# First version of a hand-synchronised Bass kernel: a graph-attention layer fused with a mean-aggregation layer, one adjacency read, five engines

A Trainium2 kernel in raw Bass, reviewed for correctness before it was run.

## The reference

~~~python
import numpy as np
import jax
import jax.numpy as jnp
def _softmax(x, axis=-1):
    return jax.nn.softmax(x, axis=axis)
def _gelu(x):
    return jax.nn.gelu(x, approximate=True)
def _silu(x):
    return jax.nn.silu(x)
def _sigmoid(x):
    return jax.nn.sigmoid(x)
def _layernorm(x, axis=-1, eps=1e-05):
    m = jnp.mean(x, axis=axis, keepdims=True)
    v = jnp.var(x, axis=axis, keepdims=True)
    return (x - m) / jnp.sqrt(v + eps)
def _scatter_add(tgt, idx, src, axis=0):
    return tgt.at[idx].add(src)
def _segment_sum(src, seg, n):
    return jax.ops.segment_sum(src, seg, n)
kernel_name = 'mk_adj_preln_d2_adj_r2_6acee7'
def setup_inputs(seed: int=0):
    np.random.seed(seed)
    _w = jnp.asarray
    def _rec_inputs():
        import jax
        import jax.numpy as jnp
        _gk = jax.random.key(seed)
        x = -0.006082 + 1.001 * jax.random.normal(jax.random.fold_in(_gk, 1), (8192, 64), jnp.float32)
        _a = jax.random.bernoulli(jax.random.fold_in(_gk, 2), 0.00195312, (8192, 8192))
        adj = _a.astype(jnp.int32)
        return (x, adj)
    x, adj = _rec_inputs()
    def _L0_gnn_setup():
        import jax, jax.numpy as jnp
        import numpy as np
        ALPHA = 0.2
        NEG_INF = -9000000000000000.0
        key = jax.random.key(seed)
        k1, k2, k3, k4 = jax.random.split(key, 4)
        N, F_IN, F_OUT = (512, 64, 64)
        h = jax.random.normal(k1, (N, F_IN), dtype=jnp.float32)
        adj = jax.random.randint(k2, (N, N), 0, 2, dtype=jnp.int32)
        lim_W = 1.414 * np.sqrt(6.0 / (F_IN + F_OUT))
        W = jax.random.uniform(k3, (F_IN, F_OUT), minval=-lim_W, maxval=lim_W, dtype=jnp.float32)
        lim_a = 1.414 * np.sqrt(6.0 / (2 * F_OUT + 1))
        a = jax.random.uniform(k4, (2 * F_OUT, 1), minval=-lim_a, maxval=lim_a, dtype=jnp.float32)
        return {'h': h, 'adj': adj, 'W': W, 'a': a}
    _L0_gnn_all = _L0_gnn_setup()
    _L0_gnn_in = {k: v for k, v in _L0_gnn_all.items() if k in ('W', 'a')}
    del _L0_gnn_all
    def _L1_gnn_setup():
        import jax, jax.numpy as jnp
        import numpy as np
        N = 8192
        D = 64
        key = jax.random.key(seed)
        k1, k2, k3 = jax.random.split(key, 3)
        x = jax.random.normal(k1, (N, D), dtype=jnp.float32)
        adj_mat = jax.random.randint(k2, (N, N), 0, 2, dtype=jnp.int32)
        U = jax.random.normal(k3, (D, D), dtype=jnp.float32)
        return {'x': x, 'adj_mat': adj_mat, 'U': U}
    _L1_gnn_all = _L1_gnn_setup()
    _L1_gnn_in = {k: v for k, v in _L1_gnn_all.items() if k in ('U',)}
    del _L1_gnn_all
    return {'x': x, 'adj': adj, 'L0_gnn_W': _L0_gnn_in['W'], 'L0_gnn_a': _L0_gnn_in['a'], 'L1_gnn_U': _L1_gnn_in['U']}
def reference(x, adj, L0_gnn_W, L0_gnn_a, L1_gnn_U):
    import jax
    import jax.numpy as jnp
    def _L0_gnn_ref(h, adj, W, a):
        import jax, jax.numpy as jnp
        import numpy as np
        ALPHA = 0.2
        NEG_INF = -9000000000000000.0
        F_OUT = W.shape[1]
        Wh = h @ W
        a1, a2 = (a[:F_OUT, 0], a[F_OUT:, 0])
        e = (Wh @ a1)[:, None] + (Wh @ a2)[None, :]
        e = jax.nn.leaky_relu(e, negative_slope=ALPHA)
        scores = jnp.where(adj > 0, e, jnp.float32(NEG_INF))
        attention = jax.nn.softmax(scores, axis=1)
        h_prime = attention @ Wh
        return jax.nn.elu(h_prime)
    def _L1_gnn_ref(x, adj_mat, U):
        import jax, jax.numpy as jnp
        import numpy as np
        N = 8192
        D = 64
        a = adj_mat.astype(x.dtype)
        deg = a.sum(axis=0)
        agg = jnp.einsum('ji,jd->id', a, x)
        out = jax.nn.relu(agg @ U.T / deg[:, None])
        return out
    h = jnp.maximum(_layernorm(x, axis=-1), 0.0)
    x = x + _L0_gnn_ref(h, adj, L0_gnn_W, L0_gnn_a)
    h = jnp.maximum(_layernorm(x, axis=-1), 0.0)
    x = x + _L1_gnn_ref(h, adj, L1_gnn_U)
    return x
_drawn_inputs = setup_inputs
def setup_inputs(seed=0):
    import zlib
    import numpy as np
    out = dict(_drawn_inputs(seed))
    spreads = {}
    factors = {}
    for name, (base, spread) in spreads.items():
        noise = np.random.default_rng([zlib.crc32(name.encode()), seed]).standard_normal(out[name].shape)
        drawn = base * np.exp(spread * noise) if base else spread * noise
        out[name] = jnp.asarray(drawn.astype(out[name].dtype))
    for name, factor in factors.items():
        out[name] = (out[name] * factor).astype(out[name].dtype)
    return out
~~~

## The kernel

A first version; none has passed the check yet.

The kernel computes both graph layers while reading the 8192 × 8192 adjacency once, cast to fp8 into a ring of twelve row-block slots. Attention avoids per-edge exponentials by splitting the leaky ReLU into two masks, with factored weights in `V` as fp16 high and low parts. The second layer's column sums run 26 units behind on the same ring slots and accumulate into `acc`. A setup phase borrows ring slots 4 to 10 for layer norm, `W`, `hT`, `Wh` and the score vectors before the steady loop begins.

~~~python
from contextlib import ExitStack
import concourse.bass as bass
from concourse import mybir
P = 128
N = 8192
D = 64
NB = N // P
B = 4
NS = NB // B
UNIT = 2048
UB = N // UNIT
UT = UNIT // P
NU = NB * UB
US = B * UB
SLOTS = 12
BODY = SLOTS * UB
LAG = US + 10
NL = NU + LAG
DX = D + 1
VW = 2 * DX
GT = 2
HW = D + 1 + D
GW = GT * HW
STAGE = 4
EPS = 1e-5
SLOPE = 0.2
LOW = 2.0 ** 11
VMAX = 2.0 ** 14
HSCALE = 2.0 ** 11
ONE8 = 56.0
F32 = mybir.dt.float32
F16 = mybir.dt.float16
BF16 = mybir.dt.bfloat16
F8 = mybir.dt.float8e4
U8 = mybir.dt.uint8
ALU = mybir.AluOpType
ACT = mybir.ActivationFunctionType
AX = mybir.AxisListType
def build(nc, x, adj, W, a, U, x1_dram, out):
    with ExitStack() as ctx:
        signals = {}
        def sb(name, shape, dt):
            return ctx.enter_context(nc.sbuf_tensor(name, shape, dt))
        def sem(name):
            if name not in signals:
                signals[name] = ctx.enter_context(nc.semaphore(name))
            return signals[name]
        ring = sb("adj_ring", [P, SLOTS * N], F8)
        tb = sb("t_rows", [P, N], F32)
        V = sb("V", [P, NB, 2 * VW], F16)
        acc = sb("sums", [P, NB, DX], F32)
        Q = sb("coded", [P, 2, UNIT], BF16)
        M = sb("masks", [P, 2, 2, UNIT], BF16)
        stage = sb("stage", [P, STAGE, GT, HW], F32)
        att = sb("att", [P, B, 2, VW], F32)
        h2 = sb("h2", [P, 3, B, HW], F16)
        xb = sb("xb", [P, B, D], F32)
        p0 = sb("p0", [P, B, DX], F32)
        p1 = sb("p1", [P, B, D], F32)
        p2 = sb("p2", [P, B, D], F32)
        small = sb("small", [P, 12, B], F32)
        ns = sb("neg_s", [P, NB], F32)
        alpha = sb("alpha", [P, NB], F32)
        beta = sb("beta", [P, NB], F32)
        ident = sb("ident", [P, P], BF16)
        identf = sb("identf", [P, P], F32)
        UTr = sb("UT", [D, D], F32)
        meanW = sb("mean_Wh", [P, D], F32)
        cst = sb("consts", [P, 16], F32)
        m56, neg_T, neg_T2, g_inv, g_max = (cst[:, i:i + 1] for i in range(5))
        stat, glob = cst[:, 8:12], cst[:, 12:16]
        def over(start, parts, *shape):
            size = 4
            for n in shape:
                size *= n
            flat = ring[0:parts, start:start + size].bitcast(F32)
            if len(shape) == 2:
                flat = flat.rearrange("p (a b) -> p a b", a=shape[0])
            if len(shape) == 3:
                flat = flat.rearrange("p (a b c) -> p a b c", a=shape[0], b=shape[1])
            return flat
        xs = over(4 * N, P, NB, D)
        vt = over(4 * N, P, 2, UT, DX)
        sq = over(6 * N, P, NB, D)
        hT = over(6 * N, P, NB // 2, P)
        Wh = over(8 * N, P, NB, D + 2)
        at = 8 * N + 4 * NB * (D + 2)
        e1, e2, z, v0, v1, v2, v3, colsum = (over(at + 256 * i, P, NB) for i in range(8))
        at += 8 * 256
        Wr, Wx = over(at, D, D), over(at + 256, P, D + 2)
        WT2, Ur = over(at + 576, D, P), over(at + 1088, D, D)
        a12, dg, stT = over(at + 1600, D, 2), over(at + 1608, 4, 4), over(at + 1624, 4, 1)
        wa2, ones = over(at + 1664, P, P), over(at + 2176, P, P)
        x1s = over(4 * N, P, NB, D)
        outs = over(6 * N, P, NB, D)
        aggT = over(8 * N, D, 2, 1024)
        rdeg, rzero = over(9 * N, P, NB), over(9 * N + 256, P, NB)
        psT = ctx.enter_context(nc.psum_tensor("psT", [P, 4, 512], F32))
        psA = ctx.enter_context(nc.psum_tensor("psA", [P, 2, 512], F32))
        psL = ctx.enter_context(nc.psum_tensor("psL", [P, 2, 512], F32))
        pT = [psT[:, 2 * i:2 * i + 2, :].rearrange("p b n -> p (b n)").bitcast(BF16) for i in range(2)]
        q_ready, t_ready = sem("q_ready"), sem("t_ready")
        m1_ready, m2_ready = sem("m1_ready"), sem("m2_ready")
        l1_done, att_ready = sem("l1_done"), sem("att_ready")
        l2_done, stage_ready = sem("l2_done"), sem("stage_ready")
        added = sem("added")
        landed = [sem(f"adj_landed{i}") for i in range(SLOTS)]
        def after(eng, signal, count):
            if not isinstance(count, int) or count > 0:
                eng.wait_ge(signal, count)
        def place(lap, r):
            lap, r = lap + r // BODY, r % BODY
            return lap, r, lap * BODY + r, lap * SLOTS + r // UB, lap * (BODY // US) + r // US
        def columns(v, lo, hi, width):
            return v[:, lo:hi].unsqueeze(2).broadcast_to([P, hi - lo, width])
        def groups(k, n):
            return [(g, slice(n // k * g, n // k * (g + 1))) for g in range(k)]
        block = ctx.enter_context(nc.Block())
        @block.sync
        def _(sp):
            sp.dma_start(xs, x.rearrange("(b p) d -> p b d", p=P)).then_inc(sem("x_landed"), 16)
            sp.dma_start(Wr, W).then_inc(sem("w_landed"), 16)
            sp.dma_start(Wx[0:D, 0:D], W).then_inc(sem("w_landed"), 16)
            sp.dma_start(Wx[D:P, 0:D], W).then_inc(sem("w_landed"), 16)
            with nc.allow_non_contiguous_dma(reason="128 numbers"):
                sp.dma_start(a12, a.rearrange("(t f) o -> f (t o)", t=2)).then_inc(sem("w_landed"), 16)
            sp.dma_start(Ur, U).then_inc(sem("u_landed"), 16)
            xv = x.rearrange("(s b p) d -> p s b d", p=P, b=B)
            x1v = x1_dram.rearrange("(s b p) d -> p s b d", p=P, b=B)
            for s in range(NS):
                if s:
                    sp.wait_ge(sem("p_xc"), s)
                    sp.wait_ge(sem("x1_stored"), 16 * s)
                sp.dma_start(xb[:], xv[:, s]).then_inc(sem("xb_landed"), 16)
                sp.wait_ge(sem("p_x1"), s + 1)
                sp.dma_start(x1v[:, s], xb[:]).then_inc(sem("x1_stored"), 16)
            sp.wait_ge(sem("x1_stored"), 16 * NS)
            sp.wait_ge(l2_done, 2 * US * (NS - 1))
            sp.dma_start(x1s, x1_dram.rearrange("(b p) d -> p b d", p=P)).then_inc(sem("x1_back"), 16)
            ov = out.rearrange("(f b p) d -> p f b d", p=P, b=8)
            for f in range(8):
                sp.wait_ge(sem("f_out"), f + 1)
                sp.dma_start(ov[:, f], outs[:, 8 * f:8 * f + 8, :]).then_inc(sem("out_stored"), 16)
            sp.wait_ge(sem("out_stored"), 16 * 8)
        @block.gpsimd
        def _(pool):
            def load(n):
                slot = n % SLOTS
                pool.dma_start(ring[:, slot * N:(slot + 1) * N], adj[n * P:(n + 1) * P, :],
                               max_dma_last_dim=8192).then_inc(landed[slot], 16)
            load(0)
            pool.memset(ident[:], 0.0).then_inc(sem("i_zero"), 1)
            pool.memset(identf[:], 0.0).then_inc(sem("i_zero"), 1)
            pool.wait_ge(sem("i_zero"), 2)
            for m in (ident, identf):
                pool.affine_select(out=m[:], in_=m[:], compare_op=ALU.not_equal, fill=1.0, base=0,
                                   pattern=[[-1, P]], channel_multiplier=1).then_inc(sem("i_ident"), 1)
            for n in range(1, B):
                load(n)
            pool.memset(acc[:], 0.0).then_inc(added, 1)
            pool.memset(h2[:], HSCALE).then_inc(sem("i_h2"), 1)
            pool.wait_ge(sem("i_done_dve"), 1)
            pool.wait_ge(sem("i_done_act"), 1)
            for n in range(B, SLOTS):
                load(n)
            def add(j):
                for g in (2 * j, 2 * j + 1):
                    ct = GT * (g % (NB // GT))
                    st = stage[:, g % STAGE]
                    pool.wait_ge(stage_ready, g + 1)
                    pool.wait_ge(added, 1 + 2 * max(0, g - NB // GT + 1))
                    pool.tensor_tensor(acc[:, ct:ct + GT, :], acc[:, ct:ct + GT, :], st[:, :, 0:DX],
                                       ALU.add).then_inc(added, 1)
                    pool.wait_ge(added, 1 + 2 * g + 1)
                    pool.tensor_tensor(acc[:, ct:ct + GT, 0:D], acc[:, ct:ct + GT, 0:D], st[:, :, DX:HW],
                                       ALU.add).then_inc(added, 1)
            flag, den, den_g, mean, var, n1, n2, rstd, recip, total, lnv, r0 = (small[:, i, :] for i in range(12))
            def over_d(v):
                return v.unsqueeze(2).broadcast_to([P, B, D])
            def post(s, k):
                def need(name):
                    pool.wait_ge(sem(name), s + 1)
                def tt(out_, in0, in1, op, name):
                    pool.tensor_tensor(out_, in0, in1, op).then_inc(sem(name), 1)
                def ts(out_, in_, c0, c1, op0, op1, name):
                    if c1 is None:
                        pool.tensor_scalar(out_, in_, c0, None, op0).then_inc(sem(name), 1)
                    else:
                        pool.tensor_scalar(out_, in_, c0, c1, op0, op1).then_inc(sem(name), 1)
                if k == 0:
                    pool.wait_ge(att_ready, 2 * B * (s + 1))
                    tt(att[:, :, 0, :], att[:, :, 0, :], att[:, :, 1, :], ALU.add, "p_w")
                    need("p_w")
                    ts(att[:, :, 1, 0:DX], att[:, :, 0, DX:VW], 1 / LOW, None, ALU.mult, None, "p_lo")
                    need("p_lo")
                    tt(p0[:], att[:, :, 0, 0:DX], att[:, :, 1, 0:DX], ALU.add, "p_v")
                if k == 1:
                    need("p_v")
                    ts(flag, p0[:, :, D], 0.0, None, ALU.is_equal, None, "p_flag")
                    need("p_flag")
                    tt(den, p0[:, :, D], flag, ALU.add, "p_den")
                    need("p_den")
                    ts(den_g, den, g_inv, None, ALU.mult, None, "p_den_g")
                    tt(p1[:], meanW[:].unsqueeze(1).broadcast_to([P, B, D]), over_d(flag), ALU.mult, "p_nf")
                    need("p_nf")
                    tt(p1[:], p1[:], p0[:, :, 0:D], ALU.add, "p_num")
                if k == 2:
                    need("p_num")
                    need("d_recip")
                    tt(p1[:], p1[:], over_d(recip), ALU.mult, "p_hp")
                    need("p_hp")
                    ts(p2[:], p1[:], 0.0, None, ALU.min, None, "p_mn")
                    need("p_mn")
                    ts(p1[:], p1[:], 0.0, -1.0, ALU.max, ALU.add, "p_mx")
                if k == 3:
                    need("p_mx")
                    need("a_exp")
                    tt(p1[:], p1[:], p2[:], ALU.add, "p_elu")
                    need("p_elu")
                    pool.wait_ge(sem("xb_landed"), 16 * (s + 1))
                    tt(xb[:], xb[:], p1[:], ALU.add, "p_x1")
                if k == 5:
                    need("d_sum")
                    ts(mean, total, 1 / D, None, ALU.mult, None, "p_mean")
                    need("p_mean")
                    tt(p1[:], xb[:], over_d(mean), ALU.subtract, "p_xc")
                if k == 7:
                    need("d_sumsq")
                    ts(var, total, 1 / D, EPS, ALU.mult, ALU.add, "p_var")
                    ts(p1[:], p1[:], 0.0, HSCALE, ALU.max, ALU.mult, "p_relu")
                if k == 8:
                    need("a_r0")
                    tt(n1, r0, r0, ALU.mult, "p_n1")
                    need("p_n1")
                    tt(n2, n1, var, ALU.mult, "p_n2")
                    need("p_n2")
                    ts(n1, n2, -0.5, 1.5, ALU.mult, ALU.add, "p_n3")
                    need("p_n3")
                    tt(rstd, r0, n1, ALU.mult, "p_rstd")
                    need("p_rstd")
                    need("p_relu")
                    tt(p1[:], p1[:], over_d(rstd), ALU.mult, "p_h")
                    need("p_h")
                    pool.wait_ge(sem("i_h2"), 1)
                    if s >= 3:
                        pool.wait_ge(l2_done, 2 * US * (s - 2))
                    pool.tensor_copy(h2[:, s % 3, :, 0:D], p1[:]).then_inc(sem("p_hi"), 1)
                    need("p_hi")
                    tt(h2[:, s % 3, :, DX:HW], p1[:], h2[:, s % 3, :, 0:D], ALU.subtract, "h2_ready")
            for u in range(US, NL + 2):
                j = u - LAG - 2
                if 0 <= j < NU:
                    add(j)
                s, k = divmod(u - US - 1, US)
                if 0 <= s < NS:
                    post(s, k)
                if j >= 0 and j % US == US - 1 and B * (j // US) + SLOTS < NB:
                    pool.wait_ge(l2_done, 2 * US * (j // US + 1))
                    for n in range(B * (j // US) + SLOTS, B * (j // US) + SLOTS + B):
                        load(n)
        @block.vector
        def _(dve):
            def need(name, count=1):
                dve.wait_ge(sem(name), count)
            dve.memset(m56, -ONE8).then_inc(sem("i_m56"), 1)
            dve.memset(ones, 1.0).then_inc(sem("i_ones"), 1)
            need("x_landed", 16)
            for g, bl in groups(4, NB):
                dve.tensor_reduce(v0[:, bl], xs[:, bl, :], AX.X, ALU.add).then_inc(sem("i_sum"), 1)
                need("i_sum", g + 1)
                dve.tensor_scalar(v1[:, bl], v0[:, bl], 1 / D, None, ALU.mult).then_inc(sem("i_mean"), 1)
                need("i_mean", g + 1)
                dve.tensor_tensor(xs[:, bl, :], xs[:, bl, :], columns(v1, bl.start, bl.stop, D),
                                  ALU.subtract).then_inc(sem("i_xc"), 1)
            for g, bl in groups(4, NB):
                need("i_sq", g + 1)
                dve.tensor_reduce(v2[:, bl], sq[:, bl, :], AX.X, ALU.add).then_inc(sem("i_sumsq"), 1)
            need("i_sumsq", 4)
            dve.tensor_scalar(v2, v2, 1 / D, EPS, ALU.mult, ALU.add).then_inc(sem("i_var"), 1)
            need("i_r0")
            dve.tensor_tensor(v0, v3, v3, ALU.mult).then_inc(sem("i_newton"), 1)
            need("i_newton", 1)
            dve.tensor_tensor(v1, v0, v2, ALU.mult).then_inc(sem("i_newton"), 1)
            need("i_newton", 2)
            dve.tensor_scalar(v0, v1, -0.5, 1.5, ALU.mult, ALU.add).then_inc(sem("i_newton"), 1)
            need("i_newton", 3)
            dve.tensor_tensor(v1, v0, v3, ALU.mult).then_inc(sem("i_newton"), 1)
            need("i_newton", 4)
            for g, bl in groups(4, NB):
                dve.scalar_tensor_tensor(out=xs[:, bl, :], in0=xs[:, bl, :], scalar=0.0,
                                         in1=columns(v1, bl.start, bl.stop, D), op0=ALU.max,
                                         op1=ALU.mult).then_inc(sem("i_h"), 1)
            need("i_ps_WT")
            dve.tensor_copy(WT2[:, 0:D], psA[0:D, 0, 0:D]).then_inc(sem("i_WT"), 1)
            dve.tensor_copy(WT2[:, D:P], psA[0:D, 0, 0:D]).then_inc(sem("i_WT"), 1)
            need("i_ps_UT")
            dve.tensor_copy(UTr[:], psL[0:D, 0, 0:D]).then_inc(sem("i_UT"), 1)
            need("i_ps_Wa")
            dve.tensor_copy(Wx[:, D:D + 2], psA[:, 1, 0:2]).then_inc(sem("i_Wa"), 1)
            need("i_Wa")
            need("i_ones")
            dve.tensor_scalar(wa2, ones, Wx[:, D + 1:D + 2], None, ALU.mult).then_inc(sem("i_wa2"), 1)
            for g in range(0, 8, 2):
                need("i_ps_hT", g + 1)
                dve.tensor_copy(hT[:, 4 * g:4 * g + 4, :].rearrange("p b n -> p (b n)"),
                                psT[:, g % 4, :]).then_inc(sem("i_hT_even"), 1)
            for g in range(0, 16, 2):
                need("i_ps_Wh", g + 1)
                dve.tensor_copy(Wh[:, 4 * g:4 * g + 4, :].rearrange("p b n -> p (b n)"),
                                psA[:, 0, 0:4 * (D + 2)]).then_inc(sem("i_Wh_even"), 1)
            need("i_Wh_even", 8)
            need("i_Wh_odd", 8)
            dve.tensor_reduce(stat[:, 0:1], Wh[:, :, D + 1], AX.X, ALU.max).then_inc(sem("i_stat"), 1)
            dve.tensor_reduce(stat[:, 1:2], Wh[:, :, 0:D], AX.XY, ALU.max,
                              apply_absolute_value=True).then_inc(sem("i_stat"), 1)
            dve.tensor_scalar(ns[:], Wh[:, :, D], -1.0, None, ALU.mult).then_inc(sem("i_neg_s"), 1)
            need("i_ps_stat")
            dve.tensor_reduce(stT[0:2], psL[0:2, 1, 0:P], AX.X, ALU.max).then_inc(sem("i_stT"), 1)
            need("i_stT")
            need("i_ident", 2)
            dve.tensor_scalar(dg[0:2, 0:2], identf[0:2, 0:2], stT[0:2], None, ALU.mult).then_inc(sem("i_dg"), 1)
            need("i_ps_glob")
            dve.tensor_copy(glob[:, 0:2], psL[:, 1, 0:2]).then_inc(sem("i_glob"), 1)
            need("i_glob")
            dve.tensor_scalar(neg_T, glob[:, 0:1], -1.0, None, ALU.mult).then_inc(sem("i_neg_T"), 1)
            dve.tensor_scalar(neg_T2, glob[:, 0:1], -SLOPE, None, ALU.mult).then_inc(sem("i_neg_T"), 1)
            dve.tensor_scalar(g_max, glob[:, 1:2], 1e-30, None, ALU.max).then_inc(sem("i_g"), 1)
            need("i_g", 1)
            dve.reciprocal(g_inv, g_max).then_inc(sem("i_g"), 1)
            dve.tensor_scalar(z, Wh[:, :, D], glob[:, 0:1], 1.0 - SLOPE, ALU.add, ALU.mult).then_inc(sem("i_z"), 1)
            need("i_z")
            dve.tensor_scalar(v0, z, 0.0, None, ALU.min).then_inc(sem("i_z_alpha"), 1)
            dve.tensor_scalar(v2, z, -1.0, 0.0, ALU.mult, ALU.min).then_inc(sem("i_z_beta"), 1)
            def coded(lap, r):
                lap, r, u, n, _ = place(lap, r)
                slot, c = r // UB, r % UB
                if c == 0:
                    dve.wait_ge(landed[slot], 16 * (lap + 1))
                after(dve, t_ready, u - 1)
                dve.scalar_tensor_tensor(
                    out=Q[:, r % 2, :], in0=tb[:, UNIT * c:UNIT * c + UNIT], scalar=ns[:, bass.ds(n, 1)],
                    in1=ring[:, slot * N + UNIT * c:slot * N + UNIT * (c + 1)].bitcast(U8),
                    op0=ALU.is_gt, op1=ALU.add).then_inc(q_ready, 1)
            def mask2(lap, r):
                lap, r, u, _, _ = place(lap, r)
                dve.wait_ge(m1_ready, u + 1)
                dve.tensor_scalar(M[:, r % 2, 1, :], pT[r % 2], ONE8, None,
                                  ALU.is_equal).then_inc(m2_ready, 1)
            def post(lap, r):
                s, k = place(lap, r)[4] - 1, r % US
                total, recip = small[:, 9, :], small[:, 8, :]
                if k == 3:
                    need("p_den_g", s + 1)
                    dve.reciprocal(recip, small[:, 2, :]).then_inc(sem("d_recip"), 1)
                if k == 6:
                    need("p_x1", s + 1)
                    dve.tensor_reduce(total, xb[:], AX.X, ALU.add).then_inc(sem("d_sum"), 1)
                if k == 9:
                    need("a_sq", s + 1)
                    dve.tensor_reduce(total, p2[:], AX.X, ALU.add).then_inc(sem("d_sumsq"), 1)
            need("i_neg_s")
            need("i_tb", 16)
            coded(0, 0)
            need("i_e")
            for c in range(4):
                tiles = slice(UT * c, UT * c + UT)
                if c:
                    need("v_lo", 2 * c)
                for k, e in enumerate((e1, e2)):
                    if c == 0 and k == 0:
                        need("i_g", 2)
                        dve.tensor_scalar(v1, e1, g_inv, VMAX * LOW, ALU.mult, ALU.mult).then_inc(sem("i_ev"), 1)
                        dve.tensor_scalar(v3, e2, g_inv, VMAX * LOW, ALU.mult, ALU.mult).then_inc(sem("i_ev"), 1)
                        need("i_ev", 2)
                    dve.tensor_scalar(vt[:, k, :, D], e[:, tiles], VMAX * LOW, None, ALU.mult).then_inc(sem("v_t"), 1)
                    dve.tensor_tensor(vt[:, k, :, 0:D], Wh[:, tiles, 0:D],
                                      columns((v1, v3)[k], tiles.start, tiles.stop, D),
                                      ALU.mult).then_inc(sem("v_t"), 1)
                if c == 0:
                    coded(0, 1)
                for k in range(2):
                    need("v_hi", 2 * c + k + 1)
                    need("v_t", 4 * c + 2 * k + 2)
                    dve.scalar_tensor_tensor(out=V[:, tiles, VW * k + DX:VW * k + VW],
                                             in0=V[:, tiles, VW * k:VW * k + DX], scalar=-LOW, in1=vt[:, k],
                                             op0=ALU.mult, op1=ALU.add).then_inc(sem("v_lo"), 1)
                if c == 0:
                    dve.tensor_reduce(colsum, Wh[:, :, 0:D].rearrange("p b d -> p d b"), AX.X,
                                      ALU.add).then_inc(sem("i_colsum"), 1)
            need("i_ps_mean")
            dve.tensor_scalar(meanW[:], psL[:, 0, 0:D], 1 / N, g_inv, ALU.mult, ALU.mult).then_inc(sem("i_done_dve"), 1)
            def unit(lap, r, ahead=True, post_too=True):
                if ahead:
                    coded(lap, r + 2)
                if post_too:
                    post(lap, r)
                mask2(lap, r)
            for r in range(BODY):
                unit(0, r, post_too=r >= US)
            with dve.Fori(1, NU // BODY) as lap:
                for r in range(BODY):
                    unit(lap, r)
            for r in range(NU % BODY):
                unit(NU // BODY, r, ahead=r + 2 < NU % BODY)
            for r in range(US):
                post(NU // BODY, NU % BODY + r)
            for f in range(8):
                tiles = slice(8 * f, 8 * f + 8)
                need("added", 1 + 2 * (NS - 1) * NB // GT + 8 * (f + 1))
                dve.reciprocal(rdeg[:, tiles], acc[:, tiles, D]).then_inc(sem("f_rdeg"), 1)
                need("f_rdeg", f + 1)
                dve.tensor_scalar(rzero[:, tiles], rdeg[:, tiles], 0.0, None, ALU.mult).then_inc(sem("f_rzero"), 1)
                need("x1_back", 16)
                need("f_rzero", f + 1)
                dve.tensor_tensor(x1s[:, tiles, :], x1s[:, tiles, :], columns(rzero, tiles.start, tiles.stop, D),
                                  ALU.add).then_inc(sem("f_x1"), 1)
                need("f_z", f + 1)
                dve.tensor_tensor(outs[:, tiles, :], psA[:, f % 2, :].rearrange("p (t d) -> p t d", t=8),
                                  columns(rdeg, tiles.start, tiles.stop, D), ALU.mult).then_inc(sem("f_mean"), 1)
                need("f_mean", f + 1)
                need("f_x1", f + 1)
                dve.scalar_tensor_tensor(out=outs[:, tiles, :], in0=outs[:, tiles, :], scalar=0.0,
                                         in1=x1s[:, tiles, :], op0=ALU.max, op1=ALU.add).then_inc(sem("f_out"), 1)
        @block.scalar
        def _(act):
            def need(name, count=1):
                act.wait_ge(sem(name), count)
            for g, bl in groups(4, NB):
                need("i_xc", g + 1)
                act.activation(sq[:, bl, :], xs[:, bl, :], ACT.Square).then_inc(sem("i_sq"), 1)
            need("i_var")
            act.activation(v0, v2, ACT.Ln).then_inc(sem("i_ln"), 1)
            need("i_ln")
            act.activation(v3, v0, ACT.Exp, scale=-0.5).then_inc(sem("i_r0"), 1)
            for g in range(1, 8, 2):
                need("i_ps_hT", g + 1)
                act.activation(hT[:, 4 * g:4 * g + 4, :].rearrange("p b n -> p (b n)"), psT[:, g % 4, :],
                               ACT.Copy).then_inc(sem("i_hT_odd"), 1)
            for g in range(1, 16, 2):
                need("i_ps_Wh", g + 1)
                act.activation(Wh[:, 4 * g:4 * g + 4, :].rearrange("p b n -> p (b n)"),
                               psA[:, 1, 0:4 * (D + 2)], ACT.Copy).then_inc(sem("i_Wh_odd"), 1)
            tv = tb[:].rearrange("p (b h n) -> p b h n", h=2, n=P)
            for g in range(16):
                need("i_ps_tb", g + 1)
                act.activation(tv[:, 4 * (g // 2):4 * (g // 2) + 4, g % 2, :],
                               psT[:, g % 4, :].rearrange("p (b n) -> p b n", n=P), ACT.Copy).then_inc(sem("i_tb"), 1)
            need("i_neg_T", 2)
            act.activation(e1, Wh[:, :, D + 1], ACT.Exp, bias=neg_T).then_inc(sem("i_e0"), 1)
            act.activation(e2, Wh[:, :, D + 1], ACT.Exp, bias=neg_T2, scale=SLOPE).then_inc(sem("i_e"), 1)
            for c in range(4):
                tiles = slice(UT * c, UT * c + UT)
                for k in range(2):
                    need("v_t", 4 * c + 2 * k + 2)
                    act.activation(V[:, tiles, VW * k:VW * k + DX], vt[:, k], ACT.Copy,
                                   scale=1 / LOW).then_inc(sem("v_hi"), 1)
            need("i_z_beta")
            act.activation(alpha[:], v0, ACT.Exp).then_inc(sem("i_alpha"), 1)
            act.activation(beta[:], v2, ACT.Exp).then_inc(sem("i_done_act"), 1)
            need("i_m56")
            need("i_alpha")
            need("i_done_act")
            def mask1(lap, r):
                _, r, u, _, _ = place(lap, r)
                after(act, l1_done, u - 1)
                act.wait_ge(t_ready, u + 1)
                act.activation(M[:, r % 2, 0, :], pT[r % 2], ACT.Relu, bias=m56).then_inc(m1_ready, 1)
            def scaled(lap, r):
                _, r, u, n, s = place(lap, r - UB)
                act.wait_ge(l1_done, u + UB)
                if (r // UB) % B == 0:
                    after(act, sem("p_v"), s)
                for k, factor in enumerate((alpha, beta)):
                    act.activation(att[:, (r // UB) % B, k, :], psA[:, (r // UB) % 2, VW * k:VW * k + VW],
                                   ACT.Copy, scale=factor[:, bass.ds(n, 1)]).then_inc(att_ready, 1)
            def staged(lap, r):
                _, r, u, _, _ = place(lap, r - 1 - LAG)
                for i in range(2):
                    act.wait_ge(l2_done, 2 * u + i + 1)
                    after(act, added, 1 + 2 * (2 * u + i - STAGE + 1))
                    act.activation(stage[:, (2 * r + i) % STAGE].rearrange("p t w -> p (t w)"),
                                   psL[:, i, 0:GW], ACT.Copy).then_inc(stage_ready, 1)
            def post(lap, r):
                s, k = place(lap, r)[4] - 1, r % US
                if k == 4:
                    need("p_mn", s + 1)
                    act.activation(p2[:], p2[:], ACT.Exp).then_inc(sem("a_exp"), 1)
                if k == 8:
                    need("p_xc", s + 1)
                    act.activation(p2[:], p1[:], ACT.Square).then_inc(sem("a_sq"), 1)
                if k == 10:
                    need("p_var", s + 1)
                    act.activation(small[:, 10, :], small[:, 4, :], ACT.Ln).then_inc(sem("a_ln"), 1)
                    need("a_ln", s + 1)
                    act.activation(small[:, 11, :], small[:, 10, :], ACT.Exp, scale=-0.5).then_inc(sem("a_r0"), 1)
            def unit(lap, r, first=False):
                mask1(lap, r)
                if r % UB == 0 and not (first and r == 0):
                    scaled(lap, r)
                if not first or r > LAG:
                    staged(lap, r)
                if not first or r >= US:
                    post(lap, r)
            for r in range(BODY):
                unit(0, r, first=True)
            with act.Fori(1, NU // BODY) as lap:
                for r in range(BODY):
                    unit(lap, r)
            for r in range(NU % BODY):
                unit(NU // BODY, r)
            for r in range(NU % BODY, NU % BODY + LAG + 1):
                if r == NU % BODY:
                    scaled(NU // BODY, r)
                if r < NU % BODY + US:
                    post(NU // BODY, r)
                staged(NU // BODY, r)
            for f in range(8):
                need("f_T", f + 1)
                after(act, sem("f_z"), f - 1)
                act.activation(aggT[:, f % 2, :], psT[0:D, 2 * (f % 2):2 * (f % 2) + 2, :].rearrange("p b n -> p (b n)"),
                               ACT.Copy).then_inc(sem("f_aggT"), 1)
        @block.tensor
        def _(pe):
            def need(name, count=1):
                pe.wait_ge(sem(name), count)
            need("i_ident", 2)
            need("w_landed", 64)
            pe.transpose(psA[0:D, 0, 0:D], Wr, identf[0:D, 0:D]).then_inc(sem("i_ps_WT"), 1)
            need("u_landed", 16)
            pe.transpose(psL[0:D, 0, 0:D], Ur, identf[0:D, 0:D]).then_inc(sem("i_ps_UT"), 1)
            for g in range(8):
                need("i_h", g // 2 + 1)
                if g >= 4:
                    need("i_hT_odd" if g % 2 else "i_hT_even", (g - 4) // 2 + 1)
                for i in range(4):
                    last = pe.transpose(psT[:, g % 4, P * i:P * i + P],
                                        xs[:, 8 * g + 2 * i:8 * g + 2 * i + 2, :].rearrange("p b d -> p (b d)"),
                                        identf[:])
                last.then_inc(sem("i_ps_hT"), 1)
            need("i_WT", 2)
            pe.matmul(psA[:, 1, 0:2], WT2, a12, start=True, stop=True).then_inc(sem("i_ps_Wa"), 1)
            need("i_Wa")
            for g in range(16):
                need("i_hT_odd" if (g // 2) % 2 else "i_hT_even", g // 4 + 1)
                if g >= 2:
                    need("i_Wh_odd" if g % 2 else "i_Wh_even", (g - 2) // 2 + 1)
                for i in range(4):
                    b = 4 * g + i
                    half = slice(D * (b % 2), D * (b % 2) + D)
                    last = pe.matmul(psA[:, g % 2, i * (D + 2):(i + 1) * (D + 2)], hT[half, b // 2, :], Wx[half, :],
                                     start=True, stop=True, skip_group_check=True)
                last.then_inc(sem("i_ps_Wh"), 1)
            need("i_wa2")
            for g in range(16):
                half = slice(D * (g % 2), D * (g % 2) + D)
                if g < 4:
                    need("i_hT_odd", 4)
                    need("i_hT_even", 4)
                else:
                    need("i_tb", g - 3)
                pe.matmul(psT[:, g % 4, :], wa2[half, :],
                          hT[half, 4 * (g // 2):4 * (g // 2) + 4, :].rearrange("p b n -> p (b n)"),
                          start=True, stop=True).then_inc(sem("i_ps_tb"), 1)
                if g == 3:
                    need("i_stat", 2)
                    pe.transpose(psL[0:2, 1, 0:P], stat[:, 0:2], identf[:]).then_inc(sem("i_ps_stat"), 1)
                    need("i_dg")
                    pe.matmul(psL[:, 1, 0:2], ones[0:2, :], dg[0:2, 0:2], start=True, stop=True).then_inc(sem("i_ps_glob"), 1)
            def transposes(lap, r):
                _, r, u, _, _ = place(lap, r)
                pe.wait_ge(q_ready, u + 1)
                after(pe, m2_ready, u - 1)
                for i in range(UT):
                    last = pe.transpose(pT[r % 2][:, P * i:P * i + P], Q[:, r % 2, P * i:P * i + P], ident[:])
                last.then_inc(t_ready, 1)
            def attend(lap, r, first):
                _, r, u, n, _ = place(lap, r)
                c = r % UB
                if c == 0:
                    after(pe, att_ready, 2 * (n - 1))
                if first and r < UB:
                    need("v_lo", 2 * (r + 1))
                pe.wait_ge(m2_ready, u + 1)
                for i in range(UT):
                    for k in range(2):
                        last = pe.matmul(psA[:, (r // UB) % 2, VW * k:VW * k + VW],
                                         M[:, r % 2, k, P * i:P * i + P],
                                         V[:, UT * c + i, VW * k:VW * k + VW],
                                         start=(c == 0 and i == 0 and k == 0), stop=(c == UB - 1 and i == UT - 1),
                                         skip_group_check=True)
                last.then_inc(l1_done, 1)
            def sums_wait(lap, r):
                _, r, u, _, s = place(lap, r)
                if r % US == 0:
                    need("h2_ready", s + 1)
                after(pe, stage_ready, 2 * u)
            def sums(lap, r):
                _, r, u, _, _ = place(lap, r)
                s0 = (r // US) * B
                for i in range(2):
                    for t in range(GT):
                        ct = 2 * GT * (r % US) + GT * i + t
                        for b in range(B):
                            slot = s0 + b
                            last = pe.matmul(psL[:, i, HW * t:HW * t + HW],
                                             ring[:, slot * N + ct * P:slot * N + ct * P + P],
                                             h2[:, (r // US) % 3, b, :],
                                             start=(t == 0 and b == 0), stop=(b == B - 1), skip_group_check=True)
                    last.then_inc(l2_done, 1)
            def unit(lap, r, first=False, ahead=True):
                if ahead:
                    transposes(lap, r + 1)
                two = not first or r >= LAG
                if two:
                    sums_wait(lap, r - LAG)
                attend(lap, r, first)
                if two:
                    sums(lap, r - LAG)
            transposes(0, 0)
            for r in range(BODY):
                unit(0, r, first=True)
                if r == 0:
                    need("i_colsum")
                    pe.matmul(psL[:, 0, 0:D], ones, colsum, start=True, stop=True).then_inc(sem("i_ps_mean"), 1)
            with pe.Fori(1, NU // BODY) as lap:
                for r in range(BODY):
                    unit(lap, r)
            for r in range(NU % BODY):
                unit(NU // BODY, r, ahead=r + 1 < NU % BODY)
            for r in range(NU % BODY, NU % BODY + LAG):
                sums_wait(NU // BODY, r - LAG)
                sums(NU // BODY, r - LAG)
            for f in range(8):
                need("added", 1 + 2 * (NS - 1) * NB // GT + 8 * (f + 1))
                after(pe, sem("f_aggT"), f - 1)
                for i in range(8):
                    last = pe.transpose(psT[0:D, 2 * (f % 2) + i // 4, P * (i % 4):P * (i % 4) + P],
                                        acc[:, 8 * f + i, 0:D], identf[:])
                last.then_inc(sem("f_T"), 1)
                need("f_aggT", f + 1)
                after(pe, sem("f_mean"), f - 1)
                if f == 0:
                    need("att_ready", 2 * NB)
                for i in range(8):
                    last = pe.matmul(psA[:, f % 2, D * i:D * i + D], aggT[:, f % 2, P * i:P * i + P], UTr[:],
                                     start=True, stop=True, skip_group_check=True)
                last.then_inc(sem("f_z"), 1)
INPUTS = ["x", "adj", "L0_gnn_W", "L0_gnn_a", "L1_gnn_U"]
def kernel(**inputs):
    import numpy as np
    import concourse.bacc as bacc
    from concourse.bass_utils import run_bass_kernel_spmd
    nc = bacc.Bacc("TRN2", target_bir_lowering=False, num_devices=1, dynamic_dma_scratch_size=2048)
    arrays, args = {}, []
    for name in INPUTS:
        arrays[name] = np.ascontiguousarray(inputs[name])
        args.append(nc.dram_tensor(name, arrays[name].shape, mybir.dt.from_np(arrays[name].dtype),
                                   kind="ExternalInput").ap())
    x1_dram = nc.dram_tensor("x1_dram", (N, D), F32, kind="Internal").ap()
    out = nc.dram_tensor("out", (N, D), F32, kind="ExternalOutput").ap()
    build(nc, *args, x1_dram, out)
    return run_bass_kernel_spmd(nc, [arrays], core_ids=[0]).results[0]["out"]
~~~

## The check

The check is the build for the chip, then a run in the instruction-level simulator with its race detector on. The run must end, and the outputs must be finite and agree with the reference within bounds. The ways it can end:

A. it passes
B. a data race: two accesses to the same memory (SBUF, PSUM or DRAM) that nothing orders, a PSUM bank conflict among them
C. a semaphore race: a wait that different increments can meet, or an increment or clear that is not ordered with a wait and can change what the wait sees
D. deadlock or hang: instructions wait on each other for ever, whether the build finds the cycle, the simulator stops, or the run times out
E. NaN or inf turns up in an output or on the way
F. wrong values: finite, but they differ from the reference by more than the check allows
G. a read of memory that was never written or still holds another tile's data, or an access out of bounds
H. the build refuses the kernel: no space, an operand or instruction that the hardware rules do not allow, or a check of the builder such as low-precision accumulation
I. the chip stops the program with an error

## The review, before the run

**Setup order between PE and DVE (least trust).** Each engine runs its own stream in order, so the waits must be followed in program order on both sides.

PE transposes `Wr` and `Ur`, then runs `for g in range(8)` into `psT[:, g % 4, ...]`. From `g = 4` a bank is reused, so it waits `need("i_hT_odd" if g % 2 else "i_hT_even", (g - 4) // 2 + 1)`. At `g = 4` this is `i_hT_even >= 1`. Only after all eight groups does PE issue `pe.matmul(psA[:, 1, 0:2], WT2, a12, ...)`, which increments `i_ps_Wa`.

DVE copies `WT2` and `UTr`, then executes `need("i_ps_Wa")`, copies `Wx[:, D:D + 2]` and builds `wa2`. Only then does it enter `for g in range(0, 8, 2)`, the sole place that increments `i_hT_even`.

- PE at `g = 4` needs `i_hT_even = 1`; the value is 0.
- DVE needs `i_ps_Wa = 1`; the value is 0, and the matmul sits behind PE's wait.
- ACT copies groups 1 and 3 (`i_hT_odd = 2`), then waits for `i_ps_hT >= 6`; PE stopped at 4.
- Pool waits on `i_done_dve`; SP waits on `p_x1`.

No other instruction increments either semaphore, and `sem(name)` returns one object per name. The cycle depends on neither data nor timing. Issuing the `Wa` matmul before the `hT` loop, or moving DVE's `Wa` block after the even copies, would break it.

**Before that point, checked for an earlier failure.**
- `i_sum`, `i_mean`, `i_xc`, `i_sq`, `i_sumsq`, `i_var`, `i_ln`, `i_r0` and `i_newton` order the DVE/ACT reuse of `v0`–`v3`, `xs` and `sq`. ACT's odd `hT` copies overwrite `sq` only after `i_h`, which follows `i_sumsq = 4`.
- `w_landed` receives four increments of 16 and is waited at 64, so no partial set meets it.
- `Wr`, `Ur` and `a12` are waited before PE reads them. `identf` is covered by `i_ident` at 2.
- DVE reads `psA` bank 0 and `psL` bank 0 while PE writes `psT` banks. No bank is shared.

**Space and build rules.**
- The named SBUF tensors sum to 223368 bytes per partition. 224 KiB less the 2048-byte scratch is 227328, so they fit narrowly.
- PSUM uses 4 + 2 + 2 = 8 banks.
- About 120 semaphores are used, of the 256 on the core, of which some are reserved.
- The overlay ends at 8N + 21632, below 12N, and misses slots 0–3, which load early.
- The int32-to-fp8 load is on the Pool queue, which the Trainium skill's "DMA: Bandwidth & Descriptors" requires for a cast.
- Transpose outputs match their input dtypes. GPSIMD never touches PSUM.

**Steady loop, were it reached.**
- `coded(r + 2)`, `transposes(r + 1)` and `mask2(r)` form a consistent two-deep chain: `Q` is guarded by `t_ready` at `u - 1`, `pT` by `m2_ready` at `u - 1` together with the `m1_ready` wait in `mask2`.
- At unit 26 PE waits `h2_ready = 1`. Its last ACT input is `a_r0` at `r = 26`, which needs `t_ready = 27`, already issued in unit 25. No cycle there.
- A slot reloads only after `l2_done` reaches `2 * US * (j // US + 1)`. Attention on that slot finished earlier on PE, and DVE's byte reads are covered transitively.
- The laps are 1 + 4, plus a 16-unit tail: 48 · 5 + 16 = 256.

**Numerics.** An fp8 one is byte 56, so `Q` takes 0, 1, 56 or 57 and the two masks separate exactly. The `HSCALE` factor cancels in `rdeg`. `UTr` gives `agg @ U.T`. The fp16 high/low pairs keep enough precision.

The first failure should be the setup cycle, unless the builder rejects an operand form first.

Chances: A 2%, B 3%, C 1%, D 88%, E 0.5%, F 1%, G 1%, H 3%, I 0.5%.

Forecast: D

## The result

The version deadlocked.

~~~text
DeadlockException: Deadlock detected!
simulate(): machine quiescent with 26 timeline(s) still parked — deadlock:
  core 0 I-174: parked on SemWait { wait: SyncWait { sync_type: semaphore, id: 134, ant_name: Some("i_done_dve"), wait_mode: sem_ge_imm, wait_value: Some(1), wait_reg: None }, receive_overhead_ns: 8 }
  core 0 I-3691: parked on SemWait { wait: SyncWait { sync_type: semaphore, id: 178, ant_name: Some("i_ps_Wa"), wait_mode: sem_ge_imm, wait_value: Some(1), wait_reg: None }, receive_overhead_ns: 7 }
  core 0 I-3693: parked on DeviceAcquire { device: Engine { engine: DVE, component: WAIT_STAGE }, role: OTHER, parts: DeviceParts { mask: 65535, mode: 0 } }
  core 0 I-4626: parked on SemWait { wait: SyncWait { sync_type: semaphore, id: 181, ant_name: Some("i_ps_hT"), wait_mode: sem_ge_imm, wait_value: Some(6), wait_reg: None }, receive_overhead_ns: 8 }
  core 0 I-4628: parked on DeviceAcquire { device: Engine { engine: Activation, component: WAIT_STAGE }, role: OTHER, parts: DeviceParts { mask: 65535, mode: 0 } }
  core 0 I-4630: parked on DeviceAcquire { device: Engine { engine: Activation, component: WAIT_STAGE }, role: OTHER, parts: DeviceParts { mask: 65535, mode: 0 } }
  core 0 I-4632: parked on DeviceAcquire { device: Engine { engine: Activation, component: WAIT_STAGE }, role: OTHER, parts: DeviceParts { mask: 65535, mode: 0 } }
  core 0 I-4634: parked on DeviceAcquire { device: Engine { engine: Activation, component: WAIT_STAGE }, role: OTHER, parts: DeviceParts { mask: 65535, mode: 0 } }
  core 0 I-4636: parked on DeviceAcquire { device: Engine { engine: Activation, component: WAIT_STAGE }, role: OTHER, parts: DeviceParts { mask: 65535, mode: 0 } }
  core 0 I-4638: parked on DeviceAcquire { device: Engine { engine: Activation, component: WAIT_STAGE }, role: OTHER, parts: DeviceParts { mask: 65535, mode: 0 } }
  core 0 I-4640: parked on DeviceAcquire { device: Engine { engine: Activation, component: WAIT_STAGE }, role: OTHER, parts: DeviceParts { mask: 65535, mode: 0 } }
  core 0 I-4642: parked on DeviceAcquire { device: Engine { engine: Activation, component: WAIT_STAGE }, role: OTHER, parts: DeviceParts { mask: 65535, mode: 0 } }
  core 0 I-4650: parked on DeviceAcquire { device: Engine { engine: Activation, component: ISSUE_QUEUE }, role: OTHER, parts: DeviceParts { mask: 65535, mode: 0 } }
  core 0 I-60: parked on SemWait { wait: SyncWait { sync_type: semaphore, id: 125, ant_name: Some("p_x1"), wait_mode: sem_ge_imm, wait_value: Some(1), wait_reg: N
~~~

## The repair

A later version passed the same check. Against the failing version:

~~~diff
--- before.py
+++ after.py
@@ -264,6 +264,16 @@
                 dve.wait_ge(sem(name), count)
             dve.memset(m56, -ONE8).then_inc(sem("i_m56"), 1)
             dve.memset(ones, 1.0).then_inc(sem("i_ones"), 1)
+            need("i_ps_WT")
+            dve.tensor_copy(WT2[:, 0:D], psA[0:D, 0, 0:D]).then_inc(sem("i_WT"), 1)
+            dve.tensor_copy(WT2[:, D:P], psA[0:D, 0, 0:D]).then_inc(sem("i_WT"), 1)
+            need("i_ps_UT")
+            dve.tensor_copy(UTr[:], psL[0:D, 0, 0:D]).then_inc(sem("i_UT"), 1)
+            need("i_ps_Wa")
+            dve.tensor_copy(Wx[:, D:D + 2], psA[:, 1, 0:2]).then_inc(sem("i_Wa"), 1)
+            need("i_Wa")
+            need("i_ones")
+            dve.tensor_scalar(wa2, ones, Wx[:, D + 1:D + 2], None, ALU.mult).then_inc(sem("i_wa2"), 1)
             need("x_landed", 16)
             for g, bl in groups(4, NB):
                 dve.tensor_reduce(v0[:, bl], xs[:, bl, :], AX.X, ALU.add).then_inc(sem("i_sum"), 1)
@@ -290,24 +300,14 @@
                 dve.scalar_tensor_tensor(out=xs[:, bl, :], in0=xs[:, bl, :], scalar=0.0,
                                          in1=columns(v1, bl.start, bl.stop, D), op0=ALU.max,
                                          op1=ALU.mult).then_inc(sem("i_h"), 1)
-            need("i_ps_WT")
-            dve.tensor_copy(WT2[:, 0:D], psA[0:D, 0, 0:D]).then_inc(sem("i_WT"), 1)
-            dve.tensor_copy(WT2[:, D:P], psA[0:D, 0, 0:D]).then_inc(sem("i_WT"), 1)
-            need("i_ps_UT")
-            dve.tensor_copy(UTr[:], psL[0:D, 0, 0:D]).then_inc(sem("i_UT"), 1)
-            need("i_ps_Wa")
-            dve.tensor_copy(Wx[:, D:D + 2], psA[:, 1, 0:2]).then_inc(sem("i_Wa"), 1)
-            need("i_Wa")
-            need("i_ones")
-            dve.tensor_scalar(wa2, ones, Wx[:, D + 1:D + 2], None, ALU.mult).then_inc(sem("i_wa2"), 1)
             for g in range(0, 8, 2):
                 need("i_ps_hT", g + 1)
                 dve.tensor_copy(hT[:, 4 * g:4 * g + 4, :].rearrange("p b n -> p (b n)"),
                                 psT[:, g % 4, :]).then_inc(sem("i_hT_even"), 1)
             for g in range(0, 16, 2):
                 need("i_ps_Wh", g + 1)
-                dve.tensor_copy(Wh[:, 4 * g:4 * g + 4, :].rearrange("p b n -> p (b n)"),
-                                psA[:, 0, 0:4 * (D + 2)]).then_inc(sem("i_Wh_even"), 1)
+                dve.tensor_copy(Wh[:, 4 * g:4 * g + 8:2, :],
+                                psA[:, 0, 0:4 * (D + 2)].rearrange("p (b n) -> p b n", b=4)).then_inc(sem("i_Wh_even"), 1)
             need("i_Wh_even", 8)
             need("i_Wh_odd", 8)
             dve.tensor_reduce(stat[:, 0:1], Wh[:, :, D + 1], AX.X, ALU.max).then_inc(sem("i_stat"), 1)
@@ -387,8 +387,6 @@
                 if c == 0:
                     dve.tensor_reduce(colsum, Wh[:, :, 0:D].rearrange("p b d -> p d b"), AX.X,
                                       ALU.add).then_inc(sem("i_colsum"), 1)
-            need("i_ps_mean")
-            dve.tensor_scalar(meanW[:], psL[:, 0, 0:D], 1 / N, g_inv, ALU.mult, ALU.mult).then_inc(sem("i_done_dve"), 1)
             def unit(lap, r, ahead=True, post_too=True):
                 if ahead:
                     coded(lap, r + 2)
@@ -397,6 +395,10 @@
                 mask2(lap, r)
             for r in range(BODY):
                 unit(0, r, post_too=r >= US)
+                if r == 1:
+                    need("i_ps_mean")
+                    dve.tensor_scalar(meanW[:], psL[:, 0, 0:D], 1 / N, g_inv, ALU.mult,
+                                      ALU.mult).then_inc(sem("i_done_dve"), 1)
             with dve.Fori(1, NU // BODY) as lap:
                 for r in range(BODY):
                     unit(lap, r)
@@ -438,8 +440,8 @@
                                ACT.Copy).then_inc(sem("i_hT_odd"), 1)
             for g in range(1, 16, 2):
                 need("i_ps_Wh", g + 1)
-                act.activation(Wh[:, 4 * g:4 * g + 4, :].rearrange("p b n -> p (b n)"),
-                               psA[:, 1, 0:4 * (D + 2)], ACT.Copy).then_inc(sem("i_Wh_odd"), 1)
+                act.activation(Wh[:, 4 * g - 3:4 * g + 4:2, :],
+                               psA[:, 1, 0:4 * (D + 2)].rearrange("p (b n) -> p b n", b=4), ACT.Copy).then_inc(sem("i_Wh_odd"), 1)
             tv = tb[:].rearrange("p (b h n) -> p b h n", h=2, n=P)
             for g in range(16):
                 need("i_ps_tb", g + 1)
@@ -528,6 +530,8 @@
             pe.transpose(psA[0:D, 0, 0:D], Wr, identf[0:D, 0:D]).then_inc(sem("i_ps_WT"), 1)
             need("u_landed", 16)
             pe.transpose(psL[0:D, 0, 0:D], Ur, identf[0:D, 0:D]).then_inc(sem("i_ps_UT"), 1)
+            need("i_WT", 2)
+            pe.matmul(psA[:, 1, 0:2], WT2, a12, start=True, stop=True).then_inc(sem("i_ps_Wa"), 1)
             for g in range(8):
                 need("i_h", g // 2 + 1)
                 if g >= 4:
@@ -537,17 +541,14 @@
                                         xs[:, 8 * g + 2 * i:8 * g + 2 * i + 2, :].rearrange("p b d -> p (b d)"),
                                         identf[:])
                 last.then_inc(sem("i_ps_hT"), 1)
-            need("i_WT", 2)
-            pe.matmul(psA[:, 1, 0:2], WT2, a12, start=True, stop=True).then_inc(sem("i_ps_Wa"), 1)
             need("i_Wa")
             for g in range(16):
                 need("i_hT_odd" if (g // 2) % 2 else "i_hT_even", g // 4 + 1)
                 if g >= 2:
                     need("i_Wh_odd" if g % 2 else "i_Wh_even", (g - 2) // 2 + 1)
                 for i in range(4):
-                    b = 4 * g + i
-                    half = slice(D * (b % 2), D * (b % 2) + D)
-                    last = pe.matmul(psA[:, g % 2, i * (D + 2):(i + 1) * (D + 2)], hT[half, b // 2, :], Wx[half, :],
+                    half = slice(D * (g % 2), D * (g % 2) + D)
+                    last = pe.matmul(psA[:, g % 2, i * (D + 2):(i + 1) * (D + 2)], hT[half, 4 * (g // 2) + i, :], Wx[half, :],
                                      start=True, stop=True, skip_group_check=True)
                 last.then_inc(sem("i_ps_Wh"), 1)
             need("i_wa2")
@@ -593,6 +594,7 @@
                 _, r, u, _, s = place(lap, r)
                 if r % US == 0:
                     need("h2_ready", s + 1)
+                    need("i_done_dve")
                 after(pe, stage_ready, 2 * u)
             def sums(lap, r):
                 _, r, u, _, _ = place(lap, r)
~~~

## Which parts matter

Each of these was run through the same check:

- only the part of the repair at lines 531 to 541 (from `for g in range(8):`) of the failing version: failed with a data race ("PsumBankConflict: PSUM bank conflict (core 0): PE WRITE(psA) and the earlier PE WRITE(psA) both use PSUM bank 4, partitions 0-31, and nothing orders them: the earlier instruction is PE instruction #36 and engine PE is only synchronized with PE instructions through #19. PSUM collision: two Tensor Engine matmuls from different row tiles (stationary operands at SBUF partitions 0 and 64, tiling mode 64x128) write the same PSUM bank quadrant (partitions 0-127 and 0-127) without ordering. The PE array runs different row tiles of one tiling mode concurrently; o")
- the repair without its part at lines 293 to 310 (from `need("i_ps_WT")`) of the failing version: failed with a data race ("RaceCondition: Single-core race (core 0) / READ(adj_ring) without proper synchronization with prior op WRITE(adj_ring) which is DVE instruction #36, but this READ is only synchronized with DVE instructions through #28. / Prior Instruction I-3701 : DVE TensorCopy wait:S[i_ps_Wa]>=1 out=[dt.float32@adj_ring_set+21248:[[24576, 128], [1, 2]]] in=[dt.float32@psA_set+512:[[1024, 128], [1, 2]]]  update:S[i_Wa]++1")
- the repair without its part at lines 441 to 442 (from `act.activation(Wh[:, 4 * g:4 * g + 4, :].rearrange("p b n -> p (b n)")`) of the failing version: failed with a data race ("RaceCondition: Single-core race (core 0) / WRITE(adj_ring) without proper synchronization with prior op WRITE(adj_ring) which is DVE instruction #37, but this WRITE is only synchronized with DVE instructions through #34. / Prior Instruction I-3704 : DVE TensorCopy wait:S[i_ps_Wh]>=1 out=[dt.float32@adj_ring_set+16384:[[24576, 128], [132, 4], [1, 66]]] in=[dt.float32@psA_set:[[1024, 128], [1, 264]]]  update:S[i_Wh_even]++1")
- the repair without its part at lines 548 to 596 (from `b = 4 * g + i`) of the failing version: failed with a data race ("PsumBankConflict: PSUM bank conflict (core 0): PE WRITE(psA) and the earlier PE WRITE(psA) both use PSUM bank 4, partitions 0-31, and nothing orders them: the earlier instruction is PE instruction #36 and engine PE is only synchronized with PE instructions through #19. PSUM collision: two Tensor Engine matmuls from different row tiles (stationary operands at SBUF partitions 0 and 64, tiling mode 64x128) write the same PSUM bank quadrant (partitions 0-127 and 0-127) without ordering. The PE array runs different row tiles of one tiling mode concurrently; o")
- only the part of the repair at lines 267 to 267 (from `need("x_landed", 16)`) of the failing version: deadlocked, as before
- only the part of the repair at lines 293 to 310 (from `need("i_ps_WT")`) of the failing version: deadlocked, as before

## Why

**The fault.** It is a cycle between PE and DVE in the setup phase, fixed by program order and independent of data or timing.

On PE, `for g in range(8)` comes first and the `i_ps_Wa` matmul comes after it. The loop writes `psT[:, g % 4, ...]` and reuses a bank from `g = 4`, where PE waits for `i_hT_even >= 1`.

On DVE, `need("i_ps_Wa")` comes first and the even `hT` copies, the only source of `i_hT_even`, come after it.

So PE at `g = 4` waits for a DVE copy behind DVE's wait, and DVE waits for a PE matmul behind PE's wait.

**The message agrees.** DVE is parked on `i_ps_Wa` at 1. ACT is parked on `i_ps_hT` at 6, which is `g + 1` for `g = 5`: it took groups 1 and 3, and PE had issued four groups. Pool (`i_done_dve`) and SP (`p_x1`) are bystanders. The `DeviceAcquire` lines shown name DVE and Activation, the two engines already held by such a wait. No PE line is printed before the cut, so PE's wait is read from the code.

**What removes it.** The PE part at 531 to 541 issues the `i_ps_Wa` matmul before the `hT` loop. Run alone, it passed the deadlock and stopped at a later PSUM bank conflict. It is a cure: the matmul then needs only `i_WT`, which DVE can produce without any `hT` group.

**The DVE move is not the cure.**
- Alone, the insertion at 267 still deadlocks. By the code, DVE then waits for `i_ps_Wa` before producing `i_h`, and PE needs `i_h` at `g = 0`.
- Alone, the part at 293 to 310 also deadlocks. By the code, it deletes the only producers of `i_WT`, so PE starves at `need("i_WT", 2)`. No message is printed for either run.
- The repair without 293 to 310 executes the block twice. DVE instruction #36 is the second copy into `Wx[:, D:D + 2]`: 32 instructions through `i_h`, then two `WT2` copies, `UTr`, `Wx`. `need("i_Wa")` was already met by the first copy. That race comes from the duplication and does not show that the deadlock needed the move.

**Faults hidden behind it.**
- The `Wh` loop alternates `half` with `b % 2` inside one group. Matmuls from rows 0 and 64 therefore write one `psA` bank unordered. PE #36 is the first `Wh` matmul: three setup instructions plus 32 transposes precede it. The repair chooses `half` by `g % 2`, so each bank sees one row tile. Without the part at 548 to 596 the conflict returns.
- That change permutes the tiles, so both `Wh` copies become strided. Without the ACT half (441 to 442), ACT's contiguous write of tiles 4 to 7 overlaps DVE's tiles 0, 2, 4, 6, and the check reports a race.
- A second cycle is visible in the code. DVE stood at `need("i_ps_mean")` before its unit loop. PE issues that matmul after `attend(0, 0)`, which waits for `m2_ready >= 1`, and `mask2` comes after DVE's wait. Moving `meanW` to after `r == 1` removes it. This was not run in isolation.
- With `meanW` computed later, `need("i_done_dve")` in `sums_wait` puts DVE's read of `psL` bank 0 directly before the `sums` writes. By the code, Pool already waits for `i_done_dve` before it can raise `h2_ready`, so no separate fault is shown here.

**Not settled.** No run separates the `need("i_done_dve")` line from the row-tile change, or tests the repair without the `meanW` move. No run tells whether the DVE block had to move at all once the PE part and the other repairs are in.

## On a chip

It would hang on a chip as well: the code gives neither wait any other producer, and the Trainium skill's "Debugging Trainium Hangs" lists an unsatisfiable set of semaphore waits as a cause of kernel hangs. PE's limited reordering would not help, because by "TensorE: Matmul & The Clock Gate" only weight loads move ahead and matmuls stay in program order.

## The review in hindsight

The forecast was right, and so was the cause. The deciding step was setting PE's bank-reuse wait, "At `g = 4` this is `i_hT_even >= 1`", against DVE's order: "Only then does it enter `for g in range(0, 8, 2)`, the sole place that increments `i_hT_even`." It also predicted ACT's stop after groups 1 and 3, and Pool's and SP's waits, all of which the message shows. Of its two proposed cures, issuing the matmul first is supported by a run; moving DVE's block after the even copies is not run.

Two real gaps lie beyond the first failure. The steady loop was called "a consistent two-deep chain" without following its entry: `need("i_ps_mean")` on DVE stands before the first `mask2`, while PE's mean matmul stands after an `attend` that waits for that mask. The same comparison of program orders would have shown it.

The PSUM check counted banks and looked at engines sharing them, but not at PE against itself. `half = slice(D * (b % 2), ...)` inside one `psA[:, g % 2, ...]` group shows two row tiles writing one bank.

## What to carry to other kernels

When a setup phase spreads over several engines, list for each wait what its producer's engine must pass before it; a bank-reuse wait part-way through a loop is as strong an edge as a data wait. Apply the same test at the entry to the steady loop, where one-off work meets the first trip. After a deadlock is found, keep reading past it, since it hides later faults: here, matmuls from different row tiles writing one PSUM bank. A moved block must be removed from its old place, or its count-one waits are met by the first copy and order nothing for the second.
